# A change to a kernel

A Trainium2 kernel in raw Bass. Each change is traced through the code before it is run; then its result is given, and at the end why.

## The inputs

From the reference program:

~~~python
kernel_name = 'mk_gps_d1_gnn_r8_8b9cd9'
~~~

The reference program's inputs, by name, type and shape:

~~~text
x: float32 [6250, 512]
src: int32 [100000]
dst: int32 [100000]
L0_gnn_W_self: float32 [512, 512]
L0_gnn_W_neigh: float32 [512, 512]
L0_gnn_bias: float32 [512]
L0_gnn_gamma: float32 [512]
L0_gnn_beta: float32 [512]
L0_mix_w_qkv: float32 [1536, 512]
L0_mix_w_out: float32 [512, 512]
L0_mix_b_out: float32 [512]
L0_ffn_gate_w: float32 [8, 512]
L0_ffn_gate_b: float32 [8]
L0_ffn_sw1: float32 [2, 256, 512]
L0_ffn_sb1: float32 [2, 256]
L0_ffn_sw2: float32 [2, 512, 256]
L0_ffn_sb2: float32 [2, 512]
L0_ffn_rw1: float32 [8, 256, 512]
L0_ffn_rb1: float32 [8, 256]
L0_ffn_rw2: float32 [8, 512, 256]
L0_ffn_rb2: float32 [8, 512]
~~~

## The kernel

This version passes the check below. Parts that the changes do not touch are left out, as marked.

~~~python
from contextlib import ExitStack
import concourse.bass as bass
from concourse import mybir
ALU = mybir.AluOpType
ACT = mybir.ActivationFunctionType
AX_X = mybir.AxisListType.X
F32 = mybir.dt.float32
F16 = mybir.dt.float16
I32 = mybir.dt.int32
U32 = mybir.dt.uint32
RMAX = bass.bass_isa.ReduceOp.max
N, D = 6250, 512
E_EDGES = 100000
T = 125
NT = N // T
G = 2
NG = NT // G
GT = G * T
KC = D // 128
SLOTS = 17
SPAN = SLOTS * 128
EPAD = E_EDGES + SPAN
EP, EC = 125, E_EDGES // 125
NE, FE = 8, 256
NS = 2
FC = (NS + NE) * FE // 128
CH = 256
CAP = -(-N // CH) * CH
MINS = -(-2 * N // CH)
MAXS = 2 * N // CH + 2 * NE
SPLIT = 9
NEWTON = 3
HID = (NS + NE) * FE
# ... lines 34 to 38 left out
def gps_layer_kernel(nc, x, edges, dst_flat, w_kv, w_q, w_sn, w_out, w_gate, w_1, w_2, b_1, b_2, rows, gate_b, out):
# ... lines 40 to 43 left out
    x2t = nc.dram_tensor("x2t", [NG, 128, 2 * KC * GT], F16).ap()
    slots = nc.dram_tensor("slots", [NE * CAP, 1], I32).ap()
    yd = nc.dram_tensor("yd", [MAXS * CH, D], F32).ap()
    with ExitStack() as ctx:
        def sb(name, shape, dt):
            return ctx.enter_context(nc.sbuf_tensor(name, shape, dt))
        names = """
            dst_in w_in0 w_in1 small_in rows_in wout_in
            consts iota_set ident_set
            mx_done mx_all mx_scale w_conv_hi w_conv_lo
            edge_cast edge_viol edge_cnt edge_sum edge_step sched_set
            x_in0 x_in1 ln_step ln_var ln_rs ln_out
            xn_hi xn_lo tab_out0 tab_out1 xt_ps xt_hi xt_lo xt_out
            k_ps k_neg v_ps k_exp k_relu v_sb kf ksum_add ctx_ps
            ksum_ps m_ps ctx_sb ksum_sb kinv_set beta_set mf_set mf_max mh_all mh_scale mh_hi mh_done
            xt_in xg_in q_ps q_neg q_exp q_relu q_phi q_u den_ps q_den q_rec q_hat q_hi q_lo
            e_in gathered_a gathered_b onehot onehot_cnt deg_step ring_in agg_half agg_ps agg_end mean_sb
            mt_ps mt_hi mt_lo h_ps h_sb h_step h_gam h_res xb att_ps x2_sb z_step
# ... lines 62 to 68 stand in the diff
            return [sem[name + "0"], sem[name + "1"]]
        Wsn = sb("Wsn", [128, 2, 8, D], F16)
        Wq = sb("Wq", [128, 2, KC, D], F16)
        Mh = sb("Mh", [128, 2, KC, D], F16)
        W1s = sb("W1s", [128, 2, KC, HID], F16)
        W2s = sb("W2s", [128, 2, FC, D], F16)
        Wg = sb("Wg", [128, 2, KC, NE], F16)
# ... lines 76 to 84 left out
        ones16 = sb("ones16", [128, 1], F16)
        half = sb("half", [128, 1], F32)
        zeros16 = sb("zeros16", [1, D], F16)
# ... lines 88 to 94 stand in the diff
        no_nodes = ohs[:, 0:2 * NE * CAP // 128].bitcast(I32)
        after = ohs[0:T, 0:2 * 3 * 2 * NT].bitcast(F32).rearrange("p (r n) -> p r n", r=3)
        row2 = ohs[0:T, 2 * 6 * NT:2 * 6 * NT + 2 * 64].bitcast(F32).rearrange("p (r n) -> p r n", r=4)
        mx = sb("mx", [128, 24], F32)
        mg = sb("mg", [128, 8], F32)
        ma = sb("ma", [128, 8], F32)
# ... lines 101 to 107 left out
        sched = sb("sched", [1, 2, 64], I32)
# ... lines 109 to 123 left out
        before = sb("before", [T, NE], F16)
# ... lines 125 to 143 left out
        at = [0]
        def carve(region, n, dt=F32, parts=128):
            words = n if dt == F32 else n // 2
            v = region[0:parts, at[0]:at[0] + words]
            at[0] += words
            assert at[0] <= region.shape[1]
            return v if dt == F32 else v.bitcast(dt)
# ... lines 151 to 159 left out
        at[0] = 0
# ... lines 161 to 166 left out
        region2 = sb("region2", [128, 11168], F32)
        at[0] = 0
# ... lines 169 to 176 left out
        at[0] = 0
# ... lines 178 to 181 left out
        at[0] = 0
        xg = carve(region2, G * D, parts=T).rearrange("p (j n) -> p j n", j=G)
        xTg = carve(region2, 2 * KC * GT, F16).rearrange("p (s k n) -> p s k n", s=2, k=KC)
        qe = carve(region2, KC * GT).rearrange("p (k n) -> p k n", k=KC)
        hh = carve(region2, G * D)
        qr = hh[:, 0:KC * GT].rearrange("p (k n) -> p k n", k=KC)
        hh = hh[0:T, :].rearrange("p (j n) -> p j n", j=G)
        qh = carve(region2, 2 * KC * GT, F16).rearrange("p (s k n) -> p s k n", s=2, k=KC)
        mean = carve(region2, G * D, parts=T).rearrange("p (j n) -> p j n", j=G)
        tn = carve(region2, G * D, parts=T).rearrange("p (j n) -> p j n", j=G)
        tab2 = carve(region2, 2 * G * D, F16, T).rearrange("p (j n) -> p j n", j=G)
        tT = carve(region2, 2 * KC * GT, F16).rearrange("p (s k n) -> p s k n", s=2, k=KC)
# ... lines 194 to 200 stand in the diff
        yr = carve(region2, G * 2 * D, parts=T).rearrange("p (j k n) -> p j k n", j=G, k=2)
        res = carve(region2, G * D, parts=T).rearrange("p (j n) -> p j n", j=G)
        sb2 = carve(region2, 2 * D, parts=T).rearrange("p (j n) -> p j n", j=2)
        bank = [ctx.enter_context(nc.psum_tensor(f"bank{b}", [128, 512], F32)) for b in range(8)]
        def two(b):
            return bank[b][:, 0:2 * GT].rearrange("p (c n) -> p c n", c=2)
        def four(b):
            return bank[b][:, 0:KC * T].rearrange("p (c n) -> p c n", c=KC)
        def parts16(b, n):
            return bank[b][:, :].bitcast(F16).rearrange("p (s k n) -> p s k n", s=2, k=KC)[:, :, :, 0:n]
        def both(j):
            return slice(j * T, (j + 1) * T)
# ... lines 213 to 221 left out
        wmm = nc.tensor.matmul
        def three(ps, xh, xl, wh, wl, first, last):
            wmm(ps, xh, wh, start=first, stop=False)
            wmm(ps, xh, wl, start=False, stop=False)
            return wmm(ps, xl, wh, start=False, stop=last)
        def past(i):
            return not isinstance(i, int) or i > 0
        def of(eng, value):
            return value if isinstance(value, int) else eng.to_reg(value)
        block = ctx.enter_context(nc.Block())
        @block.sync
        def _(sp):
# ... lines 234 to 253 left out
            sp.dma_start(Mf[0:T, 0, :], rows[3:4, :].partition_broadcast(T)).then_inc(sem["wout_in"], 16)
            sp.wait_ge(sem["w_conv_hi"], NW + 1)
            sp.wait_ge(sem["w_conv_lo"], NW + 1)
            def nodes(i):
                for j in range(G):
                    if past(i):
                        sp.wait_ge(sem["ln_out"], 2 * i + j - 1)
                    sp.dma_start(xa[j], x[bass.ds(i * GT + j * T, T), :]).then_inc(pair("x_in")[j], 16)
# ... lines 262 to 280 stand in the diff
                sp.dma_start(xTg.rearrange("p s k n -> p (s k n)"), xnt[bass.ds(i, 1), :, :].rearrange("a p n -> (a p) n")).then_inc(sem["xt_in"], 16)
            def load_x(i):
                if past(i):
                    sp.wait_ge(sem["h_res"], 2 * i)
                sp.dma_start(xg, x[bass.ds(i * GT, GT), :].rearrange("(j p) n -> p j n", j=G)).then_inc(sem["xg_in"], 16)
            def store_x2(i):
                sp.wait_ge(sem["x2_sb"], 2 * i + 2)
                sp.dma_start(x2d[bass.ds(i * GT, GT), :].rearrange("(j p) n -> p j n", j=G), x2).then_inc(sem["x2_out"], 16)
            def store_normalised(i):
                sp.wait_ge(sem["tn_hi"], 2 * i + 2)
                sp.wait_ge(sem["tn_lo"], 2 * i + 2)
                sp.dma_start(table2[bass.ds(i * GT, GT), :].rearrange("(j p) n -> p j n", j=G), tab2).then_inc(sem["rows2_out"], 16)
                sp.wait_ge(sem["tt_sb"], 2 * i + 2)
# ... lines 294 to 309 stand in the diff
            with sp.Fori(1, NG - 1) as i:
                group(i, i - 1, i + 1)
# ... lines 312 to 318 left out
            for e in range(NE):
                lo = sp.value_load(sched2[0:1, e:e + 1], min_val=2 * e, max_val=400) if e else 0
                hi = sp.value_load(sched2[0:1, e + 1:e + 2], min_val=2 * e + 2, max_val=400)
                if e == 0:
                    sp.dma_start(idx[:], slots[0:CH, :].rearrange("(p c) o -> p (c o)", p=128)).then_inc(sem["ix_in"], 16)
                with sp.Fori(lo if e else 1, hi) as r:
                    sp.wait_ge(sem["g_in"], r * 32)
                    off = nc.s_assert_within((r - lo) * CH + e * CAP, e * CAP, (e + 1) * CAP - CH,
                                              skip_runtime_bounds_check_because="an expert has tokens / CH steps, rounded up")
                    sp.dma_start(idx[:], slots[bass.ds(off, CH), :].rearrange("(p c) o -> p (c o)", p=128)).then_inc(sem["ix_in"], 16)
            sp.wait_ge(sem["x2_out"], 16 * NG)
            sp.wait_ge(sem["rows2_out"], 16 * NG)
# ... lines 331 to 350 stand in the diff
        def _(pool):
            pool.memset(ident[:], 0.0).then_inc(sem["ident_set"], 1)
# ... lines 353 to 365 left out
            pool.iota(tok[:], [[T, 2]], base=-GT, channel_multiplier=1).then_inc(sem["ident_set"], 1)
            pool.wait_ge(sem["disp_set"], 1)
            pool.dma_start(slots.rearrange("(p c) o -> p (c o)", p=128), no_nodes).then_inc(sem["slots_out"], 16)
            pool.dma_start(yd[MINS * CH:MAXS * CH, :].rearrange("(p r) (h n) -> p (r h) n", p=128, h=2),
                           no_nodes.bitcast(F32)[:, None, 0:D // 2].broadcast_to([128, (MAXS - MINS) * CH // 128 * 2, D // 2])).then_inc(sem["slots_out"], 16)
            pool.wait_ge(sem["mx_all"], 1)
            pool.partition_all_reduce(ma[:, 0:6], mg[:, 0:6], 128, RMAX).then_inc(sem["mx_all"], 1)
            def tabs(i):
# ... lines 374 to 376 left out
                for j in range(G):
                    pool.wait_ge(sem["xn_lo"], 2 * i + j + 1)
                    pool.dma_start(table[bass.ds(i * GT + j * T, T), :], tab[j]).then_inc(pair("tab_out")[j], 16)
# ... lines 380 to 384 left out
            def xt_store(i):
                for j in range(G):
                    pool.wait_ge(sem["xt_lo"], 2 * i + j + 1)
                pool.dma_start(xnt[bass.ds(i, 1), :, :].rearrange("a p n -> (a p) n"), xT.rearrange("p s k n -> p (s k n)")).then_inc(sem["xt_out"], 16)
# ... lines 389 to 393 left out
            with pool.Fori(0, NG - 1) as i:
                tabs(i + 1)
# ... lines 396 to 408 stand in the diff
                    edges_in, rows_free = pool.to_reg((r + 1) * 16), pool.to_reg(r + 1)
                    pool.wait_ge(sem["consts"], 1)
                    pool.wait_ge(sem["e_in"], edges_in)
                    pool.wait_ge(sem["agg_half"], rows_free)
# ... lines 413 to 426 stand in the diff
                pool.wait_ge(sem["consts"], 1)
                pool.wait_ge(sem["gate_dve"], placed_in)
                for j in range(G):
                    for k in range(2):
                        pool.indirect_dma_start(
# ... lines 432 to 445 stand in the diff
            pool.wait_ge(sem["agg_end"], NT)
            pool.wait_ge(sem["rows2_out"], 16 * NG)
            def rows_of(r):
                rows_free = of(pool, 2 * r)
                pool.wait_ge(sem["consts"], 1)
                if past(r):
                    pool.wait_ge(sem["ct_ps"], rows_free)
                for c in range(2):
                    pool.indirect_dma_start(
                        out=tg[:, c, :], out_offset=None, in_=table2,
                        in_offset=bass.IndirectOffsetOnAxis(ap=idx[:, c:c + 1].bitcast(U32), axis=0),
# ... lines 457 to 463 left out
                pool.wait_ge(sem["consts"], 1)
# ... lines 465 to 468 left out
            pool.wait_ge(sem["consts"], 1)
# ... lines 470 to 472 left out
            def chosen_rows(i):
                if past(i):
                    pool.wait_ge(sem["yg_in"], 64 * i)
                    pool.wait_ge(sem["d_y"], 4 * i)
                pool.tensor_copy(yi[:], pos[:, bass.ds(2 * i, 2), :].rearrange("p j k -> p (j k)")).then_inc(sem["yi_set"], 1)
                pool.tensor_copy(wcur[:], wk[:, bass.ds(2 * i, 2), :].rearrange("p j k -> p (j k)")).then_inc(sem["yi_set"], 1)
                slots_in = of(pool, 2 * i + 2)
                pool.wait_ge(sem["consts"], 1)
                pool.wait_ge(sem["yi_set"], slots_in)
                for j in range(G):
                    for k in range(2):
                        pool.indirect_dma_start(
                            out=yr[:, j, k, :], out_offset=None, in_=yd,
                            in_offset=bass.IndirectOffsetOnAxis(ap=yi[:, 2 * j + k:2 * j + k + 1].bitcast(U32), axis=0),
                        ).then_inc(sem["yg_in"], 16)
# ... lines 488 to 492 left out
        def _(act):
# ... lines 494 to 513 left out
                    act.wait_ge(sem["ctx_ps"], 2 * i + 1)
# ... lines 515 to 521 left out
                        act.wait_ge(sem["xt_out"], 16 * i)
# ... lines 523 to 535 left out
            act.wait_ge(sem["mh_done"], 1)
# ... lines 537 to 628 left out
            def shared(i):
                for e in range(NS):
                    act.wait_ge(sem["d_f1"], 2 * i + e + 1)
                    if past(i):
                        act.wait_ge(sem["d_lo"], 2 * i + e - 1)
                    for c in range(2):
                        f = 2 * e + c
                        act.activation(geld[e][:, c, :], two(e)[:, c, :], ACT.Gelu, bias=b1[:, f:f + 1],
                                       scale=sv[:, S_W1:S_W1 + 1]).then_inc(sem["d_gelu"], 1)
                    act.wait_ge(sem["d_gelu"], 4 * i + 2 * e + 2)
                    if past(i):
                        act.wait_ge(sem["d_f2"], 2 * i)
                    act.activation(hTd[e][:, 0], geld[e], ACT.Copy, scale=sg[:, HB:HB + 1]).then_inc(sem["d_hi"], 1)
# ... lines 642 to 648 left out
        def _(pe):
            pe.wait_ge(sem["edge_cnt"], NT - 1)
            pe.wait_ge(sem["edge_viol"], 2)
            pe.wait_ge(sem["consts"], 7)
            wmm(bank[7][0:1, 0:52], ones[0:EP, :], cnt[0:EP, 0:52], start=True, stop=True).then_inc(sem["edge_sum"], 1)
            pe.wait_ge(sem["ident_set"], 6)
            wmm(bank[6][:, :], zeros16[0:1, 0:128], zeros16[0:1, :], start=True, stop=False, skip_group_check=True).then_inc(sem["ctx_ps"], 1)
# ... lines 656 to 659 left out
            def turn(i):
                for j in range(G):
# ... lines 662 to 664 left out
                    for k in range(KC):
                        last = pe.transpose(four(j)[:, k, :], xn[j][:, k * 128:(k + 1) * 128], ident[0:T, 0:T])
                    last.then_inc(sem["xt_ps"], 1)
            def keys_values(i):
                for j in range(G):
# ... lines 670 to 673 left out
                    for b, done, used in ((2, "k_ps", "k_relu"), (4, "v_ps", "v_sb")):
# ... lines 675 to 677 left out
                        for k in range(KC):
                            last = three(bank[b + j][0:T, :], xT[:, 0, k, both(j)], xT[:, 1, k, both(j)],
                                         Wkv[:, 0, k, w0:w0 + D], Wkv[:, 1, k, w0:w0 + D], k == 0, k == KC - 1)
                        last.then_inc(sem[done], 1)
            def context(i):
                for j in range(G):
                    pe.wait_ge(sem["kf"], 2 * i + j + 1)
                    pe.wait_ge(sem["v_sb"], 2 * i + j + 1)
                    for p in range(KC):
                        c = slice(128 * p, 128 * p + 128)
                        last = wmm(bank[6][:, c], vf[j][:, c], kf[j][:, c], start=False, stop=False, skip_group_check=True)
                    last.then_inc(sem["ctx_ps"], 1)
# ... lines 690 to 693 left out
            with pe.Fori(1, NG - 1) as i:
# ... lines 695 to 700 left out
            for p in range(KC):
                last = wmm(bank[7][:, p:p + 1], kacc[:, 128 * p:128 * p + 128], ones[0:T, :], start=(p == 0), stop=True, skip_group_check=True)
            last.then_inc(sem["ksum_ps"], 1)
            pe.wait_ge(sem["ctx_sb"], 1)
# ... lines 705 to 711 stand in the diff
                hi = pe.value_load(sched[0:1, 1, bass.ds(t + 1, 1)], min_val=1, max_val=4000)
                if past(t):
                    pe.wait_ge(sem["mean_sb"], t)
                wmm(bank[6][0:T, :], zeros16[0:1, 0:T], zeros16[0:1, :], start=True, stop=False, skip_group_check=True)
                wmm(bank[7][0:T, 0:1], zeros16[0:1, 0:T], zeros16[0:1, 0:1], start=True, stop=False, skip_group_check=True)
                with pe.Fori(lo, hi) as r:
                    pe.wait_ge(sem["onehot_cnt"], r + 1)
                    wmm(bank[7][0:T, 0:1], ohc[:], ones16[:], start=False, stop=False, skip_group_check=True)
                    pe.wait_ge(sem["gathered_a"], (r + 1) * (16 * SPLIT))
                    for s in range(SLOTS):
                        if s == SPLIT:
                            pe.wait_ge(sem["gathered_b"], (r + 1) * (16 * (SLOTS - SPLIT)))
                        for part in range(2):
                            last = wmm(bank[6][0:T, :], oh[:, s, :], ring[:, s, part * D:(part + 1) * D],
                                       start=False, stop=False, skip_group_check=True)
                            if s == SPLIT and part == 0:
                                last.then_inc(sem["ring_in"], 1)
                        if s == SPLIT - 1:
                            last.then_inc(sem["agg_half"], 1)
                    last.then_inc(sem["agg_ps"], 1)
                wmm(bank[6][0:T, 0:1], zeros16[0:1, 0:T], zeros16[0:1, 0:1], start=False, stop=True, skip_group_check=True).then_inc(sem["agg_end"], 1)
            def turn_normalised(i):
                for j in range(G):
# ... lines 735 to 737 left out
                    for part in range(2):
                        for k in range(KC):
                            c = part * D + k * 128
                            last = pe.transpose(parts16(j, T)[:, part, k, :], tab2[:, j, c:c + 128], ident16[0:T, 0:T])
                    last.then_inc(sem["tt_ps"], 1)
            def gate(i):
                pe.wait_ge(sem["tt_sb"], 2 * i + 2)
                for j in range(G):
                    for k in range(KC):
                        last = three(bank[2][0:T, 8 * j:8 + 8 * j], tT[:, 0, k, both(j)], tT[:, 1, k, both(j)],
                                     Wg[:, 0, k, :], Wg[:, 1, k, :], k == 0, k == KC - 1)
                    last.then_inc(sem["gate_ps"], 1)
            def places(i):
                pe.wait_ge(sem["gate_dve"], GATE_STEPS * i + 9)
                for j in range(G):
                    ps = bank[3][0:T, 8 * j:8 + 8 * j]
# ... lines 754 to 756 left out
                    last = wmm(ps, ones16w[0:T, 0:T], before[:], start=False, stop=True)
                last.then_inc(sem["pos_ps"], 1)
            def group(i, prev, nxt):
# ... lines 760 to 762 left out
                for c in range(KC):
                    for k in range(KC):
                        f = slice(128 * c, 128 * c + 128)
                        ps = two(4 + c // 2)[:, c % 2, :]
                        wmm(ps, Wq[:, 0, k, f], xTg[:, 0, k, :], start=(k == 0), stop=False)
                        wmm(ps, Wq[:, 0, k, f], xTg[:, 1, k, :], start=False, stop=False)
                        last = wmm(ps, Wq[:, 1, k, f], xTg[:, 0, k, :], start=False, stop=(k == KC - 1))
# ... lines 770 to 773 left out
                for j in range(G):
                    pe.wait_ge(sem["mean_sb"], 2 * i + j + 1)
                    for k in range(KC):
                        last = pe.transpose(four(2 + j)[:, k, :], mean[:, j, k * 128:(k + 1) * 128], ident[0:T, 0:T])
# ... lines 778 to 780 left out
                for j in range(G):
# ... lines 782 to 788 left out
                    for k in range(KC):
                        last = three(bank[4 + j][0:T, :], mT[:, 0, k, both(j)], mT[:, 1, k, both(j)],
                                     Wsn[:, 0, KC + k, :], Wsn[:, 1, KC + k, :], False, k == KC - 1)
                    last.then_inc(sem["h_ps"], 1)
                    if j == 0:
                        if prev is not None:
                            pe.wait_ge(sem["tt_sb"], 2 * prev + 2)
                        for c in range(2):
                            pe.wait_ge(sem["q_u"], 4 * i + 2 * c + 2)
                            for k in range(2):
                                last = wmm(two(c)[:, k, :], blk[:], qe[:, 2 * c + k, :], start=True, stop=True)
                            last.then_inc(sem["den_ps"], 1)
                        if nxt is not None:
                            aggregate(nxt, 0)
# ... lines 803 to 808 stand in the diff
                    for k in range(KC):
                        last = three(bank[j][0:T, :], qh[:, 0, k, both(j)], qh[:, 1, k, both(j)],
                                     Mh[:, 0, k, :], Mh[:, 1, k, :], k == 0, k == KC - 1)
                    last.then_inc(sem["att_ps"], 1)
                if prev is not None:
# ... lines 814 to 819 stand in the diff
            group(1, 0, 2)
            with pe.Fori(2, NG - 1) as i:
# ... lines 822 to 828 left out
            wmm(bank[2][0:T, 0:NE], ones16w[0:T, 0:T], before[:], start=True, stop=True).then_inc(sem["cnt_ps"], 1)
            pe.wait_ge(sem["sched2_set"], 1)
            def turn_rows(r):
# ... lines 832 to 835 left out
                for c in range(2):
                    for part in range(2):
                        for k in range(KC):
                            f = part * D + k * 128
                            last = pe.transpose(parts16(2 + c, 128)[:, part, k, :], tg[:, c, f:f + 128], ident16[:, :])
                    last.then_inc(sem["ct_ps"], 1)
            def hidden(e, r):
# ... lines 843 to 846 left out
                for c in range(2):
                    f = slice(256 * (NS + e) + 128 * c, 256 * (NS + e) + 128 * c + 128)
                    ps = bank[0][:, c * CH:(c + 1) * CH]
                    for k in range(KC):
                        wmm(ps, W1s[:, 0, k, f], tTc[:, 0, k, :], start=(k == 0), stop=False)
                        wmm(ps, W1s[:, 0, k, f], tTc[:, 1, k, :], start=False, stop=False)
                        last = wmm(ps, W1s[:, 1, k, f], tTc[:, 0, k, :], start=False, stop=(k == KC - 1))
                last.then_inc(sem["ch_ps"], 1)
            def project(e, n):
                pe.wait_ge(sem["c_hi"], n)
                pe.wait_ge(sem["c_lo"], n)
                for j in range(2):
                    pe.wait_ge(sem["y_sb"], 2 * n + j)
                    for c in range(2):
                        f = 2 * (NS + e) + c
                        m = slice(128 * j, 128 * j + 128)
                        last = three(bank[4 + j][:, :], hTc[:, 0, c, m], hTc[:, 1, c, m],
                                     W2s[:, 0, f, :], W2s[:, 1, f, :], c == 0, c == 1)
                    last.then_inc(sem["cp_ps"], 1)
            turn_rows(0)
            for e in range(NE):
                lo = pe.value_load(sched2[0:1, e:e + 1], min_val=2 * e, max_val=400) if e else 0
                hi = pe.value_load(sched2[0:1, e + 1:e + 2], min_val=2 * e + 2, max_val=400)
                hidden(e, lo)
                turn_rows(lo + 1)
                if e:
                    project(e - 1, lo)
                with pe.Fori(lo + 1, hi) as r:
                    hidden(e, r)
# ... lines 876 to 913 stand in the diff
            for t, v in ((ones, 1.0), (ones16, 1.0), (half, -0.5), (zeros16, 0.0), (ones16w, 1.0), (mx, 0.0), (before, 0.0)):
                dve.memset(t[:], v).then_inc(sem["consts"], 1)
            dve.memset(no_nodes, 0).then_inc(sem["disp_set"], 1)
            dve.wait_ge(sem["ident_set"], 6)
            dve.tensor_copy(iota_f[:], iota_i[:]).then_inc(sem["iota_set"], 1)
            dve.wait_ge(sem["iota_set"], 1)
            dve.tensor_copy(iota_e[:], iota_f[:, 0:NE]).then_inc(sem["iota_set"], 1)
            dve.wait_ge(sem["iota_set"], 2)
            ts(eoff[:], iota_e[:], float(CAP), None, ALU.mult).then_inc(sem["disp_set"], 1)
            dve.wait_ge(sem["ident_set"], 9)
            dve.tensor_copy(ident16[:], ident[:]).then_inc(sem["disp_set"], 1)
            dve.tensor_copy(tri16[:], tri[:]).then_inc(sem["disp_set"], 1)
            ts(thr[:, 0:NT], iota_f[:, 0:NT], float(T), None, ALU.mult).then_inc(sem["iota_set"], 1)
# ... lines 927 to 930 left out
            dve.wait_ge(sem["iota_set"], 3)
# ... lines 932 to 972 left out
            dve.tensor_copy(sched[:, 0, 0:NT], ST[:, 0:NT]).then_inc(sem["sched_set"], 1)
# ... lines 974 to 1020 left out
                    dve.wait_ge(sem["consts"], 1)
# ... lines 1022 to 1033 left out
                    dve.wait_ge(sem["consts"], 1)
# ... lines 1035 to 1059 left out
            def keys(i):
                for j in range(G):
                    dve.wait_ge(sem["k_ps"], 2 * i + j + 1)
                    ts(ke[j], bank[2 + j][0:T, :], sv[0:T, S_KV:S_KV + 1], 0.0, ALU.mult, ALU.min).then_inc(sem["k_neg"], 1)
                for j in range(G):
                    dve.wait_ge(sem["k_relu"], 2 * i + j + 1)
                    dve.wait_ge(sem["k_exp"], 2 * i + j + 1)
                    dve.wait_ge(sem["ctx_ps"], 2 * i + 1)
                    dve.wait_ge(sem["ksum_add"], 2 * i + 1)
                    tt(kf[j], ke[j], kr[j], ALU.add).then_inc(sem["kf"], 1)
            def lo_t(i):
                for j in range(G):
                    dve.wait_ge(sem["xt_hi"], 2 * i + j + 1)
                    tt(xT[:, 1, :, both(j)], four(j), xT[:, 0, :, both(j)], ALU.subtract).then_inc(sem["xt_lo"], 1)
            rows_a(0)
            lo_t(0)
            with dve.Fori(0, NG - 1) as i:
                rows_a(i + 1)
# ... lines 1078 to 1083 stand in the diff
            dve.wait_ge(sem["wout_in"], 32)
            dve.wait_ge(sem["rows_in"], 48)
            tt(beta_bc[0:T, :], beta_bc[0:T, :], Mf[0:T, 0, :], ALU.add).then_inc(sem["beta_set"], 1)
            dve.wait_ge(sem["ksum_ps"], 1)
            ts(ksum[:], bank[7][:, 0:KC], 1e-30, None, ALU.max).then_inc(sem["ksum_sb"], 1)
            dve.wait_ge(sem["ksum_sb"], 1)
# ... lines 1090 to 1092 left out
            for p in range(KC):
                dve.wait_ge(sem["m_ps"], p + 1)
                ts(Mf[:, p, :], bank[p][:, :], kinv[:, p:p + 1], None, ALU.mult).then_inc(sem["mf_set"], 1)
# ... lines 1096 to 1101 stand in the diff
            dve.wait_ge(sem["mh_hi"], 1)
# ... lines 1103 to 1123 stand in the diff
                dve.wait_ge(sem["deg_step"], 4 * g + 2 * j + 1)
                dve.reciprocal(dg[:, j, 1:2], dg[:, j, 0:1]).then_inc(sem["deg_step"], 1)
                dve.wait_ge(sem["deg_step"], 4 * g + 2 * j + 2)
                if past(g):
                    dve.wait_ge(sem["mt_ps"], 2 * g)
                ts(mean[:, j, :], bank[6][0:T, :], dg[:, j, 1:2], None, ALU.mult).then_inc(sem["mean_sb"], 1)
            def split_normalised(i):
                for j in range(G):
                    dve.wait_ge(sem["tn_hi"], 2 * i + j + 1)
                    tt(tab2[:, j, D:2 * D], tn[:, j, :], tab2[:, j, 0:D], ALU.subtract).then_inc(sem["tn_lo"], 1)
            def gate(i):
                done, base = sem["gate_dve"], GATE_STEPS * i
                dve.wait_ge(sem["gate_ps"], 2 * i + 2)
                stt(gl[:], bank[2][0:T, 0:16].rearrange("p (j e) -> p j e", j=G), sv[0:T, S_G:S_G + 1],
                    gateb_bc[0:T, None, :].broadcast_to([T, G, NE]), ALU.mult, ALU.add).then_inc(done, 1)
                logits_in = of(dve, base + 1)
                dve.wait_ge(sem["consts"], 1)
# ... lines 1141 to 1144 left out
                dve.wait_ge(sem["consts"], 1)
# ... lines 1146 to 1179 left out
            def group(i, prev, nxt):
                dve.wait_ge(sem["xg_in"], 16 * (i + 1))
                tt(xg, xg, beta_bc[0:T, None, :].broadcast_to([T, G, D]), ALU.add).then_inc(sem["xb"], 1)
                if prev is not None:
                    split_normalised(prev)
                for c in range(2):
# ... lines 1186 to 1190 left out
                    ts(qe[:, cc, :], two(4 + c), sv[:, S_Q:S_Q + 1], 0.0, ALU.mult, ALU.min).then_inc(sem["q_neg"], 1)
                for j in range(G):
                    dve.wait_ge(sem["mt_hi"], 2 * i + j + 1)
                    tt(mT[:, 1, :, both(j)], four(2 + j), mT[:, 0, :, both(j)], ALU.subtract).then_inc(sem["mt_lo"], 1)
                for c in range(2):
                    cc = slice(2 * c, 2 * c + 2)
                    dve.wait_ge(sem["q_exp"], 2 * i + c + 1)
# ... lines 1198 to 1204 stand in the diff
                    ts(qr[:, cc, :], two(c), 1e-8, None, ALU.add).then_inc(sem["q_den"], 1)
                    dve.wait_ge(sem["q_den"], 2 * i + c + 1)
                    dve.reciprocal(qr[:, cc, :], qr[:, cc, :]).then_inc(sem["q_rec"], 1)
                    dve.wait_ge(sem["q_rec"], 2 * i + c + 1)
                    stt(qe[:, cc, :], qe[:, cc, :], QS, qr[:, cc, :], ALU.mult, ALU.mult).then_inc(sem["q_hat"], 1)
                for c in range(2):
                    cc = slice(2 * c, 2 * c + 2)
                    dve.wait_ge(sem["q_hi"], 2 * i + c + 1)
                    tt(qh[:, 1, cc, :], qe[:, cc, :], qh[:, 0, cc, :], ALU.subtract).then_inc(sem["q_lo"], 1)
                if nxt is not None:
                    means(nxt, 0)
# ... lines 1216 to 1222 stand in the diff
                normal(i, hh, sem["h_sb"], sem["h_step"], 1.0)
                for j in range(G):
                    stt(hh[:, j, :], hh[:, j, :], mv[:, j, 0:1], gamma_bc[0:T, :], ALU.subtract, ALU.mult).then_inc(sem["h_gam"], 1)
# ... lines 1226 to 1238 left out
                for j in range(G):
                    if past(i):
                        dve.wait_ge(sem["tn_lo"], 2 * i)
                    ts(tn[:, j, :], x2[:, j, :], mv[:, j, 0:1], rs[:, j, :], ALU.subtract, ALU.mult).then_inc(sem["tn_sb"], 1)
                if prev is not None:
# ... lines 1244 to 1254 stand in the diff
            with dve.Fori(2, NG - 1) as i:
                group(i, i - 1, i + 1)
            group(NG - 1, NG - 2, None)
# ... lines 1258 to 1265 left out
            ts(CN[:, 0:NE], bank[2][0:T, 0:NE], CH - 1.0, 1.0 / CH, ALU.add, ALU.mult).then_inc(stepped, 1)
# ... lines 1267 to 1269 left out
            ts(sched2[:, 0:NE], CN[:, 0:NE], -0.5 + 0.5 / CH, 2.0, ALU.add, ALU.max).then_inc(stepped, 1)
# ... lines 1271 to 1321 left out
            dve.wait_ge(sem["sb2_in"], 32)
            tt(sb2[:, 0, :], sb2[:, 0, :], sb2[:, 1, :], ALU.add).then_inc(sem["sb2_sum"], 1)
            dve.wait_ge(sem["sb2_sum"], 1)
            def combine(i):
                for e in range(NS):
                    dve.wait_ge(sem["d_hi"], 2 * i + e + 1)
                    stt(hTd[e][:, 1], geld[e], sg[:, HB:HB + 1], hTd[e][:, 0], ALU.mult, ALU.subtract).then_inc(sem["d_lo"], 1)
                dve.wait_ge(sem["dx_in"], 16 * (i + 1))
                tt(acc, acc, sb2[:, 0:1, :].broadcast_to([T, G, D]), ALU.add).then_inc(sem["sb2_sum"], 1)
                dve.wait_ge(sem["yg_in"], 64 * (i + 1))
                dve.wait_ge(sem["sb2_sum"], i + 2)
# ... lines 1333 to 1335 left out
                            dve.wait_ge(sem["d_y"], 4 * i + j + 1)
                        stt(acc[:, j, :], yr[:, j, k, :], wcur[:, 2 * j + k:2 * j + k + 1], acc[:, j, :], ALU.mult, ALU.add).then_inc(sem["d_y"], 1)
                for j in range(G):
                    dve.wait_ge(sem["d_y"], 4 * i + 3 + j)
                    dve.wait_ge(sem["d_f2"], 2 * i + j + 1)
                    if past(i):
                        dve.wait_ge(sem["d_out"], 16 * i)
                    stt(res[:, j, :], bank[2 + j][0:T, :], sv[0:T, S_W2:S_W2 + 1], acc[:, j, :], ALU.mult, ALU.add).then_inc(sem["d_res"], 1)
# ... lines 1344 to 1385 left out
~~~

## The check

Each version is built for the chip and then run in the instruction-level simulator with its race detector on. The run must end, and the outputs must be finite and agree with the reference within bounds. A version can fail by a data race, a semaphore race, a deadlock, NaN or inf, wrong values, a read of memory that it has not written, or a refusal by the build. The simulator fills memory that was never written with NaN and refuses most reads of bytes that still belong to an earlier tile.

## Change 1, to the kernel above

~~~diff
--- before.py
+++ after.py
@@ -62,7 +62,7 @@
             tn_sb tn_hi tn_lo tt_ps tt_sb gate_ps gate_dve gate_exp pos_ps
             rows2_out x2t_out x2_out scat slots_out disp_set yd_pos cnt_ps cnt_step sched2_set
             b2_in ix_in g_in ct_ps ct_act ct_dve ch_ps c_gelu c_hi c_lo cp_ps y_sb y_st
-            sb2_in sb2_sum dt_in dx_in yi_set yg_in d_f1 d_gelu d_hi d_lo d_f2 d_y d_res d_out
+            sb2_in sb2_sum dt_in0 dt_in1 dx_in yi_set yg_in d_f1 d_gelu d_hi d_lo d_f2 d_y d_res d_out
         """.split()
         sem = {n: ctx.enter_context(nc.semaphore(n)) for n in names}
         def pair(name):
@@ -88,7 +88,7 @@
         iota_i = sb("iota_i", [128, T], I32)
         iota_f = sb("iota_f", [128, T], F32)
         iota_e = sb("iota_e", [128, NE], F32)
-        ebuf = sb("ebuf", [128, 2 * SLOTS], I32)
+        ebuf = [sb(f"ebuf{j}", [128, 2 * SLOTS], I32) for j in range(G)]
         ohs = sb("ohs", [128, SLOTS * T + SLOTS * T % 2], F16)
         oh = ohs[:, 0:SLOTS * T].rearrange("p (s n) -> p s n", s=SLOTS)
         ohc = sb("ohc", [128, T], F16)
@@ -194,7 +194,7 @@
         x2 = carve(region2, G * D, parts=T).rearrange("p (j n) -> p j n", j=G)
         mT = carve(region2, 2 * KC * GT, F16).rearrange("p (s k n) -> p s k n", s=2, k=KC)
         at[0] = 0
-        tTd = carve(region2, 2 * KC * GT, F16).rearrange("p (s k n) -> p s k n", s=2, k=KC)
+        tTd = [carve(region2, 2 * KC * GT, F16).rearrange("p (s k n) -> p s k n", s=2, k=KC) for _ in range(2)]
         geld = [carve(region2, 2 * GT).rearrange("p (c n) -> p c n", c=2) for _ in range(NS)]
         hTd = [carve(region2, 2 * 2 * GT, F16).rearrange("p (s c n) -> p s c n", s=2, c=2) for _ in range(NS)]
         acc = carve(region2, G * D, parts=T).rearrange("p (j n) -> p j n", j=G)
@@ -262,19 +262,25 @@
             nodes(0)
             with sp.Fori(1, NG) as i:
                 nodes(i)
-            for j in range(G):
-                sp.wait_ge(pair("tab_out")[j], 16 * NG)
-            sp.wait_ge(sem["xt_out"], 16 * NG)
-            sp.wait_ge(sem["mh_done"], 1)
-            def edge_steps(t):
+            def edge_steps(g, j):
+                t = 2 * g + j
                 first = sp.value_load(sched[0:1, 0, bass.ds(t, 1)], min_val=0, max_val=E_EDGES)
                 lo = sp.value_load(sched[0:1, 1, bass.ds(t, 1)], min_val=0, max_val=4000)
                 hi = sp.value_load(sched[0:1, 1, bass.ds(t + 1, 1)], min_val=1, max_val=4000)
                 with sp.Fori(lo, hi) as r:
-                    sp.wait_ge(sem["ring_in"], r + 1)
+                    later = (r - lo + 63) // 64 & 1
+                    halves, rows = sp.to_reg(r + 1), sp.to_reg(later * r + 1)
+                    sp.wait_ge(sem["agg_half"], halves)
+                    sp.wait_ge(sem["ring_in"], rows)
                     off = nc.s_assert_within((first + (r - lo) * SPAN) * 2, 0, 2 * E_EDGES,
                                               skip_runtime_bounds_check_because="a tile has edges / SPAN steps, rounded up")
-                    sp.dma_start(ebuf[:], edges[bass.ds(off, 2 * SPAN)].rearrange("(p q) -> p q", p=128)).then_inc(sem["e_in"], 16)
+                    sp.dma_start(ebuf[j][:], edges[bass.ds(off, 2 * SPAN)].rearrange("(p q) -> p q", p=128)).then_inc(sem["e_in"], 16)
+            sp.wait_ge(sem["sched_set"], 1)
+            edge_steps(0, 0)
+            for j in range(G):
+                sp.wait_ge(pair("tab_out")[j], 16 * NG)
+            sp.wait_ge(sem["xt_out"], 16 * NG)
+            sp.wait_ge(sem["m_ps"], KC)
             def load_xt(i):
                 if past(i):
                     sp.wait_ge(sem["h_ps"], 2 * i)
@@ -294,16 +300,15 @@
                 sp.dma_start(x2t[bass.ds(i, 1), :, :].rearrange("a p n -> (a p) n"), tT.rearrange("p s k n -> p (s k n)")).then_inc(sem["x2t_out"], 16)
             def group(i, prev, nxt):
                 if nxt is not None:
-                    edge_steps(2 * nxt)
+                    edge_steps(nxt, 0)
                 if prev is not None:
                     store_normalised(prev)
                 if nxt is not None:
-                    edge_steps(2 * nxt + 1)
+                    edge_steps(nxt, 1)
                     load_xt(nxt)
                     load_x(nxt)
                 store_x2(i)
-            edge_steps(0)
-            edge_steps(1)
+            edge_steps(0, 1)
             load_xt(0)
             load_x(0)
             group(0, None, 1)
@@ -331,20 +336,32 @@
             sp.wait_ge(sem["x2t_out"], 16 * NG)
             for k in range(NS):
                 sp.dma_start(sb2[:, k, :], b_2[NE + k:NE + k + 1, :].partition_broadcast(T)).then_inc(sem["sb2_in"], 16)
+            def load_turned(i, b, used=True):
+                if used:
+                    sp.wait_ge(sem["d_f1"], 2 * i - 2)
+                sp.dma_start(tTd[b].rearrange("p s k n -> p (s k n)"), x2t[bass.ds(i, 1), :, :].rearrange("a p n -> (a p) n")).then_inc(pair("dt_in")[b], 16)
             def loads(i):
-                if past(i):
-                    sp.wait_ge(sem["d_f1"], 2 * i)
-                sp.dma_start(tTd.rearrange("p s k n -> p (s k n)"), x2t[bass.ds(i, 1), :, :].rearrange("a p n -> (a p) n")).then_inc(sem["dt_in"], 16)
                 if past(i):
                     sp.wait_ge(sem["d_res"], 2 * i)
                 sp.dma_start(acc, x2d[bass.ds(i * GT, GT), :].rearrange("(j p) n -> p j n", j=G)).then_inc(sem["dx_in"], 16)
             def store(i):
                 sp.wait_ge(sem["d_res"], 2 * i + 2)
                 sp.dma_start(out[bass.ds(i * GT, GT), :].rearrange("(j p) n -> p j n", j=G), res).then_inc(sem["d_out"], 16)
+            load_turned(0, 0, False)
             loads(0)
-            with sp.Fori(0, NG - 1) as i:
-                loads(i + 1)
-                store(i)
+            load_turned(1, 1, False)
+            with sp.Fori(0, (NG - 3) // 2) as m:
+                load_turned(2 * m + 2, 0)
+                loads(2 * m + 1)
+                store(2 * m)
+                load_turned(2 * m + 3, 1)
+                loads(2 * m + 2)
+                store(2 * m + 1)
+            load_turned(NG - 1, 0)
+            loads(NG - 2)
+            store(NG - 3)
+            loads(NG - 1)
+            store(NG - 2)
             store(NG - 1)
             sp.wait_ge(sem["d_out"], 16 * NG)
         @block.gpsimd
@@ -396,13 +413,13 @@
                 sums(i)
                 xt_store(i + 1)
             sums(NG - 1)
-            pool.wait_ge(sem["mf_max"], 1)
-            pool.partition_all_reduce(ma[:, 6:7], mg[:, 6:7], 128, RMAX).then_inc(sem["mh_all"], 1)
             for j in range(G):
                 pool.wait_ge(pair("tab_out")[j], 16 * NG)
             pool.wait_ge(sem["xt_out"], 16 * NG)
-            pool.wait_ge(sem["m_ps"], KC)
-            def gathers(t):
+            pool.wait_ge(sem["ctx_ps"], 2 * NG + 1)
+            pool.wait_ge(sem["ksum_ps"], 1)
+            def gathers(g, j):
+                t = 2 * g + j
                 lo = pool.value_load(sched[0:1, 1, bass.ds(t, 1)], min_val=0, max_val=4000)
                 hi = pool.value_load(sched[0:1, 1, bass.ds(t + 1, 1)], min_val=1, max_val=4000)
                 with pool.Fori(lo, hi) as r:
@@ -413,14 +430,14 @@
                     for s in range(SPLIT):
                         pool.indirect_dma_start(
                             out=ring[:, s, :], out_offset=None, in_=table,
-                            in_offset=bass.IndirectOffsetOnAxis(ap=ebuf[:, 2 * s:2 * s + 1].bitcast(U32), axis=0),
+                            in_offset=bass.IndirectOffsetOnAxis(ap=ebuf[j][:, 2 * s:2 * s + 1].bitcast(U32), axis=0),
                         ).then_inc(sem["gathered_a"], 16)
                     pool.wait_ge(sem["consts"], 1)
                     pool.wait_ge(sem["agg_ps"], rows_free)
                     for s in range(SPLIT, SLOTS):
                         pool.indirect_dma_start(
                             out=ring[:, s, :], out_offset=None, in_=table,
-                            in_offset=bass.IndirectOffsetOnAxis(ap=ebuf[:, 2 * s:2 * s + 1].bitcast(U32), axis=0),
+                            in_offset=bass.IndirectOffsetOnAxis(ap=ebuf[j][:, 2 * s:2 * s + 1].bitcast(U32), axis=0),
                         ).then_inc(sem["gathered_b"], 16)
             def dispatch(i):
                 placed_in = of(pool, GATE_STEPS * i + 17)
@@ -432,14 +449,16 @@
                             out=slots, out_offset=bass.IndirectOffsetOnAxis(ap=posi[:, j, k:k + 1].bitcast(U32), axis=0),
                             in_=tok[:, j:j + 1], in_offset=None,
                         ).then_inc(sem["scat"], 16)
-            gathers(0)
-            gathers(1)
+            gathers(0, 0)
+            pool.wait_ge(sem["mf_max"], 1)
+            pool.partition_all_reduce(ma[:, 6:7], mg[:, 6:7], 128, RMAX).then_inc(sem["mh_all"], 1)
+            gathers(0, 1)
             pool.wait_ge(sem["slots_out"], 32)
-            gathers(2)
-            gathers(3)
+            gathers(1, 0)
+            gathers(1, 1)
             with pool.Fori(1, NG - 1) as i:
-                gathers(2 * i + 2)
-                gathers(2 * i + 3)
+                gathers(i + 1, 0)
+                gathers(i + 1, 1)
                 dispatch(i - 1)
             dispatch(NG - 2)
             dispatch(NG - 1)
@@ -705,7 +724,6 @@
             pe.wait_ge(sem["wout_in"], 32)
             for p in range(KC):
                 wmm(bank[p][:, :], ctxT[:, p, :], WoutT[:, p, :], start=True, stop=True).then_inc(sem["m_ps"], 1)
-            pe.wait_ge(sem["mh_done"], 1)
             def aggregate(g, j):
                 t = 2 * g + j
                 lo = pe.value_load(sched[0:1, 1, bass.ds(t, 1)], min_val=0, max_val=4000)
@@ -803,6 +821,7 @@
                         if prev is not None:
                             pe.wait_ge(sem["mt_lo"], 2 * i + 2)
                             gate(prev)
+                pe.wait_ge(sem["mh_done"], 1)
                 pe.wait_ge(sem["q_hi"], 2 * i + 2)
                 pe.wait_ge(sem["q_lo"], 2 * i + 2)
                 for j in range(G):
@@ -814,6 +833,8 @@
                     places(prev)
                 if nxt is not None:
                     aggregate(nxt, 1)
+            pe.wait_ge(sem["ksum_sb"], 1)
+            pe.wait_ge(sem["mf_set"], KC)
             aggregate(0, 0)
             aggregate(0, 1)
             group(0, None, 1)
@@ -876,38 +897,46 @@
                     turn_rows(r + 1)
                     project(e, r)
             project(NE - 1, hi)
-            def shared(i):
-                pe.wait_ge(sem["dt_in"], 16 * (i + 1))
-                for e in range(NS):
-                    if past(i):
-                        pe.wait_ge(sem["d_gelu"], 4 * i - 2 + 2 * e)
+            def hidden_shared(i, b, e):
+                if e == 0:
+                    pe.wait_ge(pair("dt_in")[b], 8 * (i + 2) if b == 0 else 8 * (i + 1))
+                if past(i):
+                    pe.wait_ge(sem["d_gelu"], 4 * i - 2 + 2 * e)
+                for c in range(2):
+                    f = slice(256 * e + 128 * c, 256 * e + 128 * c + 128)
+                    ps = two(e)[:, c, :]
+                    for k in range(KC):
+                        wmm(ps, W1s[:, 0, k, f], tTd[b][:, 0, k, :], start=(k == 0), stop=False)
+                        wmm(ps, W1s[:, 0, k, f], tTd[b][:, 1, k, :], start=False, stop=False)
+                        last = wmm(ps, W1s[:, 1, k, f], tTd[b][:, 0, k, :], start=False, stop=(k == KC - 1))
+                last.then_inc(sem["d_f1"], 1)
+            def project_shared(i, e):
+                pe.wait_ge(sem["d_hi"], 2 * i + e + 1)
+                pe.wait_ge(sem["d_lo"], 2 * i + e + 1)
+                for j in range(G):
+                    if past(i) and e == 0:
+                        pe.wait_ge(sem["d_res"], 2 * i + j - 1)
                     for c in range(2):
-                        f = slice(256 * e + 128 * c, 256 * e + 128 * c + 128)
-                        ps = two(e)[:, c, :]
-                        for k in range(KC):
-                            wmm(ps, W1s[:, 0, k, f], tTd[:, 0, k, :], start=(k == 0), stop=False)
-                            wmm(ps, W1s[:, 0, k, f], tTd[:, 1, k, :], start=False, stop=False)
-                            last = wmm(ps, W1s[:, 1, k, f], tTd[:, 0, k, :], start=False, stop=(k == KC - 1))
-                    last.then_inc(sem["d_f1"], 1)
-                for e in range(NS):
-                    pe.wait_ge(sem["d_hi"], 2 * i + e + 1)
-                    pe.wait_ge(sem["d_lo"], 2 * i + e + 1)
-                    for j in range(G):
-                        if past(i) and e == 0:
-                            pe.wait_ge(sem["d_res"], 2 * i + j - 1)
-                        for c in range(2):
-                            f = 2 * e + c
-                            last = three(bank[2 + j][0:T, :], hTd[e][:, 0, c, both(j)], hTd[e][:, 1, c, both(j)],
-                                         W2s[:, 0, f, :], W2s[:, 1, f, :], f == 0, f == 2 * NS - 1)
-                        if e == NS - 1:
-                            last.then_inc(sem["d_f2"], 1)
+                        f = 2 * e + c
+                        last = three(bank[2 + j][0:T, :], hTd[e][:, 0, c, both(j)], hTd[e][:, 1, c, both(j)],
+                                     W2s[:, 0, f, :], W2s[:, 1, f, :], f == 0, f == 2 * NS - 1)
+                    if e == NS - 1:
+                        last.then_inc(sem["d_f2"], 1)
             last_rows = pe.value_load(sched2[0:1, NE:NE + 1], min_val=2 * NE, max_val=400)
             pe.wait_ge(sem["ct_act"], last_rows + 1)
             pe.wait_ge(sem["ct_dve"], last_rows + 1)
             pe.wait_ge(sem["c_gelu"], 2 * last_rows)
-            shared(0)
-            with pe.Fori(1, NG) as i:
-                shared(i)
+            hidden_shared(0, 0, 0)
+            hidden_shared(0, 0, 1)
+            project_shared(0, 0)
+            with pe.Fori(0, (NG - 1) // 2) as m:
+                for b in (1, 0):
+                    i = 2 * m + 2 - b
+                    hidden_shared(i, b, 0)
+                    project_shared(i - 1, 1)
+                    hidden_shared(i, b, 1)
+                    project_shared(i, 0)
+            project_shared(NG - 1, 1)
         @block.vector
         def _(dve):
             tt, ts, stt = dve.tensor_tensor, dve.tensor_scalar, dve.scalar_tensor_tensor
@@ -1078,6 +1107,22 @@
                 keys(i)
                 lo_t(i + 1)
             keys(NG - 1)
+            def onehots(g, j):
+                t = 2 * g + j
+                lo = dve.value_load(sched[0:1, 1, bass.ds(t, 1)], min_val=0, max_val=4000)
+                hi = dve.value_load(sched[0:1, 1, bass.ds(t + 1, 1)], min_val=1, max_val=4000)
+                value = of(dve, 3 + t)
+                dve.wait_ge(sem["consts"], 1)
+                dve.wait_ge(sem["iota_set"], value)
+                with dve.Fori(lo, hi) as r:
+                    dve.wait_ge(sem["e_in"], (r + 1) * 16)
+                    dve.wait_ge(sem["agg_ps"], r + 1)
+                    tt(oh, iota_f[:, None, :].broadcast_to([128, SLOTS, T]),
+                       ebuf[j][:, 1:2 * SLOTS:2][:, :, None].broadcast_to([128, SLOTS, T]), ALU.is_equal).then_inc(sem["onehot"], 1)
+                    dve.wait_ge(sem["onehot"], r + 1)
+                    with nc.allow_low_precision("counts of at most 17 are whole numbers in float16"):
+                        dve.tensor_reduce(ohc[:], oh.rearrange("p s n -> p n s"), AX_X, ALU.add).then_inc(sem["onehot_cnt"], 1)
+                ts(iota_f[:], iota_f[:], float(T), None, ALU.add).then_inc(sem["iota_set"], 1)
             dve.wait_ge(sem["ctx_ps"], 2 * NG + 1)
             tt(ctxT, bank[6][:, :].rearrange("p (k n) -> p k n", k=KC), blk[:, None, :].broadcast_to([128, KC, 128]),
                ALU.mult).then_inc(sem["ctx_sb"], 1)
@@ -1096,6 +1141,9 @@
             dve.wait_ge(sem["mf_set"], KC)
             dve.tensor_reduce(mg[:, MH:MH + 1], Mf.rearrange("p k n -> p (k n)"), AX_X, ALU.max,
                               apply_absolute_value=True).then_inc(sem["mf_max"], 1)
+            dve.wait_ge(sem["disp_set"], 4)
+            dve.wait_ge(sem["slots_out"], 32)
+            onehots(0, 0)
             dve.wait_ge(sem["mh_all"], 1)
             scales(MH, MH + 1, sem["mh_scale"], 0)
             ts(sv[:, S_ATT:S_ATT + 1], si[:, MH:MH + 1], 1 / QS, None, ALU.mult).then_inc(sem["mh_scale"], 1)
@@ -1103,21 +1151,6 @@
             stt(Mh[:, 1].rearrange("p k n -> p (k n)"), Mf.rearrange("p k n -> p (k n)"), sg[:, MH:MH + 1],
                 Mh[:, 0].rearrange("p k n -> p (k n)"), ALU.mult, ALU.subtract).then_inc(sem["mh_done"], 1)
             dve.wait_ge(sem["mh_done"], 1)
-            def onehots(t):
-                lo = dve.value_load(sched[0:1, 1, bass.ds(t, 1)], min_val=0, max_val=4000)
-                hi = dve.value_load(sched[0:1, 1, bass.ds(t + 1, 1)], min_val=1, max_val=4000)
-                value = of(dve, 3 + t)
-                dve.wait_ge(sem["consts"], 1)
-                dve.wait_ge(sem["iota_set"], value)
-                with dve.Fori(lo, hi) as r:
-                    dve.wait_ge(sem["e_in"], (r + 1) * 16)
-                    dve.wait_ge(sem["agg_ps"], r + 1)
-                    tt(oh, iota_f[:, None, :].broadcast_to([128, SLOTS, T]),
-                       ebuf[:, 1:2 * SLOTS:2][:, :, None].broadcast_to([128, SLOTS, T]), ALU.is_equal).then_inc(sem["onehot"], 1)
-                    dve.wait_ge(sem["onehot"], r + 1)
-                    with nc.allow_low_precision("counts of at most 17 are whole numbers in float16"):
-                        dve.tensor_reduce(ohc[:], oh.rearrange("p s n -> p n s"), AX_X, ALU.add).then_inc(sem["onehot_cnt"], 1)
-                ts(iota_f[:], iota_f[:], float(T), None, ALU.add).then_inc(sem["iota_set"], 1)
             def means(g, j):
                 dve.wait_ge(sem["agg_end"], 2 * g + j + 1)
                 ts(dg[:, j, 0:1], bank[7][0:T, 0:1], 1.0, None, ALU.max).then_inc(sem["deg_step"], 1)
@@ -1198,7 +1231,7 @@
                     dve.wait_ge(sem["q_relu"], 2 * i + c + 1)
                     tt(qe[:, cc, :], qe[:, cc, :], qr[:, cc, :], ALU.add).then_inc(sem["q_phi"], 1)
                 if nxt is not None:
-                    onehots(2 * nxt)
+                    onehots(nxt, 0)
                 for c in range(2):
                     cc = slice(2 * c, 2 * c + 2)
                     dve.wait_ge(sem["den_ps"], 2 * i + c + 1)
@@ -1216,7 +1249,7 @@
                 if prev is not None:
                     gate(prev)
                 if nxt is not None:
-                    onehots(2 * nxt + 1)
+                    onehots(nxt, 1)
                 for j in range(G):
                     dve.wait_ge(sem["h_ps"], 2 * i + j + 1)
                     stt(hh[:, j, :], bank[4 + j][0:T, :], sv[0:T, S_H:S_H + 1], bias_bc[0:T, :], ALU.mult, ALU.add).then_inc(sem["h_sb"], 1)
@@ -1244,11 +1277,8 @@
                     places(prev)
                 if nxt is not None:
                     means(nxt, 1)
-            dve.wait_ge(sem["disp_set"], 4)
-            dve.wait_ge(sem["slots_out"], 32)
-            onehots(0)
             means(0, 0)
-            onehots(1)
+            onehots(0, 1)
             means(0, 1)
             group(0, None, 1)
             group(1, 0, 2)
~~~

### Trace

1. Hunks in order.
   - Names: `dt_in` becomes `dt_in0 dt_in1`.
   - `ebuf` becomes a list of two [128, 34] I32 tensors.
   - `tTd` becomes two carves of `region2`, so later carves shift.
   - SP: `edge_steps(g, j)` waits on `agg_half` and on `ring_in` with `later`. Tile 0's steps move ahead of the `tab_out` waits, and `mh_done` becomes `m_ps` >= 4.
   - SP tail: `load_turned` is split from `loads` and runs two groups ahead.
   - Pool: `gathers(0, 0)` moves ahead of the `mf_max` reduction; `m_ps` becomes `ctx_ps` plus `ksum_ps`.
   - PE: `mh_done` moves into `group`; `ksum_sb` and `mf_set` are waited before `aggregate(0, 0)`; the `shared` loop is skewed.
   - DVE: `onehots` is defined earlier, and `onehots(0, 0)` runs before `mh_all`.

2. Space. F16 carves take n // 2 words. tTd 2 x 1000, geld 2 x 500, hTd 2 x 500, acc 1024, yr 2048, res 1024, sb2 1024 give 9120 words against 11168. The carve assert holds. `ebuf` grows by 136 bytes. Closed.

3. `later = (r - lo + 63) // 64 & 1`. At r - lo = 0 it is 63 // 64 = 0. At 1 to 64 it is 1. At 65 it would be 2 & 1 = 0, a hole. Can a tile reach it? 100000 edges / 2176 is at most 46 steps, so r - lo is at most 45. Closed by E_EDGES and SPAN. The product `later * r` is of two run-time values; its handling belongs to the builder and is not shown.

4. Can a load overwrite an `ebuf` still in use?
   - Within a tile: `ring_in` >= r + 1 is met, given the starting 1 that the old wait already needed at r = 0, by step r - 1's matmul at s == SPLIT. That matmul follows PE's waits on `gathered_b` and `onehot_cnt` of r - 1. Both users of `ebuf[j]` are done.
   - First step of a tile: only `agg_half` >= r + 1 binds, raised in step r - 1 at s = 8. Gathers B of r - 1 may be in flight, but they read `ebuf[1 - j]`. The last use of `ebuf[j]` is step r - 2 or earlier, and PE passed `gathered_b` >= (r - 1) * 136 (8 slots of 17 - 9, 16 each gives 128; corrected: (r - 1) * 128) before step r - 1.
   - This needs at least one step in each tile. The computation of the step counts is left out; about 2000 edges per tile make an empty one implausible.

5. `e_in` is still one semaphore for two buffers. The Trainium skill's DMA page warns that two DMAs in flight on one semaphore can satisfy a wait early. Load r waits for `agg_half` >= r + 1, hence `gathered_a` of r - 1, hence Pool's `e_in` >= 16 r. Only one load is ever in flight, so (r + 1) * 16 is met by exactly one set of increments. Closed.

6. Early `edge_steps(0, 0)` reads `sched` after `sched_set` >= 1. The printed increment is on the copy into `sched[:, 0, 0:NT]`. The write of row 1 is in left-out lines, so its order against this increment cannot be settled here.

7. Deadlock at the start? DVE: `mf_set`, `mf_max`, then `onehots(0, 0)`, which needs `disp_set` 4 (no_nodes, eoff, ident16, tri16), `slots_out` 32 (two Pool DMAs issued early), `e_in` 16 and `agg_ps` 1. Pool issues `gathers(0, 0)` before waiting `mf_max`. PE starts `aggregate(0, 0)` after `ksum_sb` and `mf_set` 4, both earlier on DVE. If tile 0 has two steps, SP waits for step 0, and neither PE nor Pool needs a later SP item for that. DVE then takes `mh_all`, for which Pool is free after `gathers(0, 0)`, then `mh_done` and `means(0, 0)`. PE's `aggregate(0, 1)` wants `mean_sb` 1, and DVE reaches it before `onehots(0, 1)`. No cycle.

8. `oh` shares `ohs` with `no_nodes`. Both Pool DMAs reading `no_nodes` are covered by the moved `slots_out` 32 wait. `iota_set` needs 3 + 0, made by the three early increments; after tile 0 it is 4 = 3 + 1.

9. PSUM at `aggregate(0, 0)`. Bank 6 was read by the `ctxT` op, closed by `ctx_sb`. Bank 7 was read by `ksum`, closed by the new `ksum_sb` wait. Banks 0 to 3 were read into `Mf`, closed by `mf_set` 4. `Mh` is first read after the moved `mh_done` wait in `group`.

10. The early ring gathers now wait `ctx_ps` 51 and `ksum_ps` 1 instead of `m_ps`. These end PE's reads of `kf`, `vf` and `kacc`. Whether `ctxT` or `WoutT` shares bytes with `ring` lies in left-out carves. The same holds for `Mf` against `xg`/`xTg`: with one step in tile 1, SP can reach `load_xt(0)` before `mh_done`. SP's `m_ps` wait covers the reads of `ctxT` and `WoutT`. The printed lines show no overlap for `Mf`, which already takes a row before the node loads begin.

11. SP tail, NG = 25. Prologue turned 0, 1 and loads 0. Eleven trips: m = 0 does turned 2, loads 1, store 0, turned 3, loads 2, store 1; m = 5 starts at turned 12; m = 10 ends with turned 23, loads 22, store 21. Then turned 24, loads 23, store 22, loads 24, store 23, store 24. Each index appears once. Reuse: turned i waits `d_f1` >= 2i - 2, which is both hidden parts of group i - 2. For i = 2 that is 2. Correct.

12. `dt_in` counts. b = 0: i = 0 gives 16, i = 2 gives 32, i = 24 gives 208 = 13 x 16. b = 1: i = 1 gives 16, i = 23 gives 192 = 12 x 16. Each buffer's next load waits for its reader, so one DMA is in flight per semaphore.

13. PE tail: m = 0..11 gives i = 1, 2 up to 23, 24. Bank e: `d_gelu` >= 4i - 2 + 2e is the last gelu of (i - 1, e). Banks 2 and 3 open with f = 0 in `project_shared(i, 0)` after `d_res` 2i - 1 and 2i, and close in `project_shared(i, 1)`. Between them PE writes only bank 0 (hidden e = 0 of i + 1), so no start clears their bits.

14. Deadlock in the skew? ACT's `hTd` write for (i, 0) needs `d_f2` 2i, from `project_shared(i - 1, 1)`. That waits only `d_hi`/`d_lo` 2i, from the previous group. DVE finishes both `d_lo` of i before it asks for `d_f2` 2i + 1, and `hidden_shared(i, b, 1)` precedes `project_shared(i, 0)`. At i = 1: `d_f1` 3, `d_f2` 2, `d_res` 2, `d_f1` 4, `d_hi` 3. SP has turned i + 1 queued on `d_f1` 2i, independent of `d_res` i. Runs through; the final `project_shared(24, 1)` follows the loop.

15. Shifted phase-D bytes. `tTd[1]` covers words 1000 to 2000, over `xg`/`xTg`; `sb2` covers 8096 to 9120, over `tab2` and `tT`. Their PE readers precede `turn_rows`, and SP's last `idx` load waits `g_in`, hence Pool's `ct_ps`. The DMA readers are closed by `rows2_out` and `x2t_out`. Closed as far as printed.

16. Weighing: no certain fault. The riskiest new access is the first-step `ebuf` load, closed by `sp.wait_ge(sem["agg_half"], halves)`. What remains is possible aliasing of `Mf` or `ctxT` and the order of `sched` row 1, both unseen. The forecast is a pass, with a data race as the main alternative.

Verdict before the run: it passes the check (chance of passing: 75 in 100).

### Result

The version passed the check.

## Why change 1 passed

A near version failed with a semaphore race:

~~~text
SemaphoreRace: SP (I-284) increments semaphore 169:e_in from 16 to 32 and is not ordered after Pool (I-1191)'s wait for it >= 16, which can be met by SP (I-211) (incremented it to 16) and also by this update: on hardware the wait may pass after either.
~~~

From that version to this one:

~~~diff
--- before.py
+++ after.py
@@ -265,14 +265,12 @@
             def edge_steps(g, j):
                 t = 2 * g + j
-                before = sp.value_load(sched[0:1, 1, bass.ds(t - 1, 1)], min_val=0, max_val=4000) if past(t) else 0
                 first = sp.value_load(sched[0:1, 0, bass.ds(t, 1)], min_val=0, max_val=E_EDGES)
                 lo = sp.value_load(sched[0:1, 1, bass.ds(t, 1)], min_val=0, max_val=4000)
                 hi = sp.value_load(sched[0:1, 1, bass.ds(t + 1, 1)], min_val=1, max_val=4000)
-                earlier = of(sp, before + 1)
-                sp.wait_ge(sem["consts"], 1)
-                sp.wait_ge(sem["ring_in"], earlier)
                 with sp.Fori(lo, hi) as r:
                     later = (r - lo + 63) // 64 & 1
-                    sp.wait_ge(sem["ring_in"], sp.to_reg(later * r + 1))
+                    halves, rows = sp.to_reg(r + 1), sp.to_reg(later * r + 1)
+                    sp.wait_ge(sem["agg_half"], halves)
+                    sp.wait_ge(sem["ring_in"], rows)
                     off = nc.s_assert_within((first + (r - lo) * SPAN) * 2, 0, 2 * E_EDGES,
                                               skip_runtime_bounds_check_because="a tile has edges / SPAN steps, rounded up")
~~~

All tiles' edge loads raise one semaphore, `e_in`. Pool and DVE both wait for `(r + 1) * 16`, so load r must not raise it until both waits for load r - 1 are past or load r - 1's own increments have been made.

The near version let a tile's first step through on `sp.wait_ge(sem["ring_in"], earlier)` with `earlier` = `before + 1`, where `before` is the first step of the previous tile. That covers only steps older than that tile. Inside the loop, `later` is 0 at the first step, so only `ring_in` >= 1 is asked. Likely with a one-step tile 0, SP issued tile 1's load after its `tab_out`, `xt_out` and `m_ps` waits, none of which follows Pool's `e_in` wait or the completion of tile 0's load, and I-284 took `e_in` from 16 to 32 without being ordered after Pool's wait for 16 (I-1191) or after the increments which that wait counted (I-211).

Here `sp.wait_ge(sem["agg_half"], halves)` asks for r + 1. Its last increment comes in PE's step r - 1, after PE's waits on `gathered_a` and `onehot_cnt`. The first follows Pool's `e_in` wait, the second DVE's. The two `ebuf` tensors protect the bytes, not the count.

The message points to the rule: an update that can also meet a wait must be ordered after it or after the increments that the wait counted. The Trainium skill's DMA page gives the hazard on the chip for two DMAs in flight on one semaphore. Whether the near version fails on a chip is not run.

The trace in hindsight. Step 5 decided it: it asks whether one `e_in` can serve two buffers and closes with `agg_half` >= r + 1, `gathered_a` and Pool's wait. It leaves out DVE's `e_in` wait, which `onehot_cnt` orders and which is also safe because load r comes after load r - 1's increments. Step 16 names the same line, but for the bytes of `ebuf`.

Step 4 corrects its own 136 to 128.

Left-out lines or guesses: the starting counts of `ring_in` and `agg_half` (steps 4 and 7), at least one step per tile (4), row 1 of `sched` (6), and aliasing of `ring`, `ctxT` and `Mf` (10). The pass leaves no failure from these in the tested run; it does not show the carves.

To carry over. When a load is allowed to run one step ahead into a second buffer but keeps its single completion semaphore, check that every engine's wait for the previous load, or that load's completion, is ordered before the new load is issued, as well as that the buffer is free.
